# A change to a kernel

A Trainium2 kernel in Tile for eight cores. Each change is traced through the code before it is run; then its result is given, and at the end why.

## The inputs

From the reference program:

~~~python
kernel_name = 'mk_metaformer_d1_conv_nchw512_c7bd1d'
~~~

The reference program's inputs, by name, type and shape, before any split over the cores:

~~~text
x: bfloat16 [8, 512, 32, 32]
L0_conv_Wq: bfloat16 [512, 512]
L0_conv_bq: bfloat16 [512]
L0_conv_Wk: bfloat16 [512, 512]
L0_conv_bk: bfloat16 [512]
L0_conv_Wv: bfloat16 [512, 512]
L0_conv_bv: bfloat16 [512]
L0_conv_Wo: bfloat16 [512, 512]
L0_conv_bo: bfloat16 [512]
L0_ffn_Wa: bfloat16 [3, 160, 160]
L0_ffn_ba: bfloat16 [3, 160]
L0_ffn_Ws: bfloat16 [3, 160, 160]
L0_ffn_bs: bfloat16 [3, 160]
~~~

## The kernel

This version passes the check below. Parts that the changes do not touch are left out, as marked.

~~~python
# ... lines 1 to 4 stand in the diff
BF = mybir.dt.bfloat16
FP16 = mybir.dt.float16
I32 = mybir.dt.int32
AF = mybir.ActivationFunctionType
ALU = mybir.AluOpType
AX = mybir.AxisListType
ENG = mybir.EngineType
MAGIC = 12582912.0
RC_LO, RC_HI = 1e-25, 1e28
CORES = ("core_a", "core_b", "hbm")
CT_ORDER = [0, 2, 3, 1]
# ... lines 16 to 24 left out
def kernel(tc, ins, outs):
    nc = tc.nc
    with (
        tc.sbuf_pool(name="keep", bufs=1) as keep,
        tc.sbuf_pool(name="work", bufs=2) as work,
        tc.psum_pool(name="ps_s", bufs=2) as ps_s,
        tc.psum_pool(name="ps_o", bufs=2) as ps_o,
        tc.psum_pool(name="ps_m", bufs=2) as ps_m,
    ):
        every = [keep.tile([128, 7, 4, 512], BF, name=f"every{p}") for p in range(2)]
        early_cm = tc.sbuf_pool(name="early", bufs=1)
        with tc.collective(
            replica_groups=[list(range(8))], shared_outs=[e[:] for e in every], sems=6
        ) as cc:
            with tc.manual_schedule(engines={ENG.PE}):
                _body(tc, nc, ins, outs, keep, work, ps_s, ps_o, ps_m, every, cc, early_cm)
def _body(tc, nc, ins, outs, keep, work, ps_s, ps_o, ps_m, every, cc, early_cm):
    early = early_cm.__enter__()
    nc.scalar.preload_act_table_set("natural_log_exp_and_others")
    x = keep.tile([128, 4, 1024], BF, name="x")
    xd = ins["x"][0].rearrange("(t p) h w -> p t (h w)", p=128)
    for t in range(4):
# ... lines 47 to 53 stand in the diff
    brow = keep.tile([1, 2, 512], BF, name="brow")
    nc.gpsimd.dma_start(out=brow[:, 0, :], in_=ins["L0_conv_bv"].rearrange("(o c) -> o c", o=1))
# ... lines 56 to 103 stand in the diff
        for ot in range(4):
            nc.tensor.transpose(p[:, ot, :], wnat[n][:, ot, 128 * ct:128 * ct + 128], ident[:])
        dst = wT[n][:, ct, :].rearrange("p (a b) -> p a b", a=4)
        if on_act:
            nc.scalar.activation(dst, p[:], AF.Copy)
        else:
            nc.vector.tensor_copy(dst, p[:])
    bv_rep = keep.tile([128, 512], F32, name="bv_rep")
    bo_rep = keep.tile([128, 512], F32, name="bo_rep")
    xb = keep.tile([128, 4, 1024], BF, name="xb")
    def bias_rows(i):
        p = ps_m.tile([128, 512], F32, name="p", tag="m")
        nc.tensor.matmul(p[:], lhsT=ones1[:], rhs=brow[:, i, :], start=True, stop=True)
        nc.scalar.activation((bv_rep, bo_rep)[i][:], p[:], AF.Copy)
        if i == 1:
            for t in range(4):
# ... lines 120 to 151 stand in the diff
            nc.tensor.matmul(p[:], lhsT=xn[:, t, 128 * kt:128 * kt + 128], rhs=wT["Wv"][:, t, :], start=t == 0, stop=t == 3)
        nc.vector.tensor_tensor(out=v[:, kt, :, 0:64], in0=p[:].rearrange("p (h d) -> p h d", h=8),
                                in1=bv_rep[:].rearrange("p (h d) -> p h d", h=8), op=ALU.add)
# ... lines 155 to 172 stand in the diff
        if h == 0:
            on_of[par, hp] = work.tile([128, 2, 2, 2, 64], BF, name="on")
        on = on_of[par, hp]
        ov = o[:, 0:260].rearrange("p (t e) -> p t e", e=65)
        rc = rc_all[:, 4 * par + hp, 4 * h:4 * h + 4]
        nc.vector.reciprocal(rc, ov[:, :, 64])
        nc.vector.tensor_tensor(
            out=on[:, h].rearrange("p c j d -> p j c d"),
            in0=ov[:, :, 0:64].rearrange("p (j c) d -> p j c d", j=2),
            in1=rc.rearrange("p (j c) -> p j c", j=2).unsqueeze(3).to_broadcast([128, 2, 2, 64]),
            op=ALU.mult)
    def transpose_o(par, hp):
        on = on_of[par, hp]
        p = ps_m.tile([128, 4, 128], BF, name="p", tag="m")
# ... lines 187 to 198 stand in the diff
    def values(o, hp, h, kt, pt):
        for t in range(4):
            nc.tensor.matmul(o[:, 65 * t:65 * t + 65], lhsT=pt[:, h, 128 * t:128 * t + 128],
                             rhs=v[:, kt, 2 * hp + h, :], start=kt == 0 and t == 0, stop=kt == 7 and t == 3,
                             skip_group_check=True)
    def attention(groups, fillers, before):
        pts = {}
        o = {}
        for i in range(len(groups) + 1):
            for f in before.get(i, ()):
                f()
            if i < len(groups):
                par, hp, kt = groups[i]
                pts[i] = [scores(par, hp, kt), scores(par, hp, kt + 1)]
            fill = list(fillers.get(i, ()))
# ... lines 214 to 216 left out
            if i > 0:
                par, hp, kt = groups[i - 1]
                for h in range(2):
                    if kt == 0:
                        o[h] = ps_o.tile([128, 512], F32, name="o", tag="o")
                    for d in range(2):
                        values(o[h], hp, h, kt + d, pts[i - 1][d])
                    if kt == 6:
                        normalize(par, hp, h, o[h])
            for f in fill[half:]:
                f()
    flag = [keep.tile([1, 1], I32, name=f"flag{par}") for par in range(2)]
    def check_sums(par):
        rcs = rc_all[:, 4 * par:4 * par + 4, :]
        inside = work.tile([128, 4, 8], F32, name="inside")
        nc.vector.tensor_scalar(inside[:], rcs, RC_LO, RC_HI, op0=ALU.max, op1=ALU.min)
        nc.vector.tensor_tensor(out=inside[:], in0=inside[:], in1=rcs, op=ALU.is_equal)
        low = work.tile([128, 1], BF, name="low")
# ... lines 235 to 253 stand in the diff
                    nc.vector.tensor_scalar(top[:], top[:], -0.125, None, op0=ALU.mult)
                    nc.scalar.activation(pr, s[:], AF.Exp, bias=top[:], scale=0.125)
                    p = ps_m.tile([128, 8, 128], BF, name="p", tag="m")
                    for kt in range(8):
                        nc.tensor.transpose(p[:, kt, :], pr[:, kt // 4, 128 * (kt % 4):128 * (kt % 4) + 128], ident[:])
# ... lines 259 to 269 stand in the diff
    w1T = keep.tile([128, 3, 128], BF, name="w1T")
    w2T = keep.tile([128, 3, 3, 128], BF, name="w2T")
    w3T = keep.tile([128, 3, 4], BF, name="w3T")
    for tl in (nat1, nat2, nat3):
        nc.gpsimd.memset(tl[:], 0.0)
    for i, (wn, bn) in enumerate((("Wa", "ba"), ("Ws", "bs"))):
        w, b = ins["L0_ffn_" + wn], ins["L0_ffn_" + bn]
        col = lambda l, lo, hi: b[l, lo:hi].rearrange("(p o) -> p o", o=1)
# ... lines 278 to 283 left out
        q.dma_start(out=nat2[:, i, 128 * i:128 * i + 128], in_=w[1, 0:128, 0:128])
        q.dma_start(out=nat2[:, i, r:r + 32], in_=w[1, 0:128, 128:160])
        q.dma_start(out=nat2[:, i, 320:321], in_=col(1, 0, 128))
        q.dma_start(out=nat2[32 * i:32 * i + 32, 2, 128 * i:128 * i + 128], in_=w[1, 128:160, 0:128])
        q.dma_start(out=nat2[32 * i:32 * i + 32, 2, r:r + 32], in_=w[1, 128:160, 128:160])
        q.dma_start(out=nat2[32 * i:32 * i + 32, 2, 320:321], in_=col(1, 128, 160))
        q.dma_start(out=nat3[2 * i:2 * i + 2, 128 * i:128 * i + 128], in_=w[2, 100:102, 0:128])
        q.dma_start(out=nat3[2 * i:2 * i + 2, r:r + 32], in_=w[2, 100:102, 128:160])
# ... lines 292 to 297 stand in the diff
        p = ps_m.tile([128, 3, 128], BF, name="p", tag="m")
        if u == 0:
            for i in range(3):
                nc.tensor.transpose(p[:, i, :], nat1[:, i, :], ident[:])
            nc.vector.tensor_copy(w1T[:], p[:])
        elif u < 4:
            for ot in range(3):
                nc.tensor.transpose(p[:, ot, :], nat2[:, ot, 128 * (u - 1):128 * u], ident[:])
            nc.vector.tensor_copy(w2T[:, u - 1], p[:])
        else:
# ... lines 308 to 414 stand in the diff
        nc.vector.tensor_tensor(out=tmp[:], in0=f[:, :, 0], in1=msk[:, :, 0], op=ALU.subtract)
        nc.vector.tensor_tensor(out=msk[:, :, 1], in0=tmp[:], in1=f[:, :, 2], op=ALU.mult)
        act1 = late.tile([128, 4], F32, name="act1")
        nc.vector.tensor_tensor(out=act1[:], in0=msk[:, :, 0], in1=msk[:, :, 1], op=ALU.add)
        act2 = late.tile([128, 4], F32, name="act2")
        nc.vector.tensor_scalar(act2[:], act1[:], 2.0, None, op0=ALU.mult)
        yield
        h1 = late.tile([128, 3, 2, 512], BF, name="h1")
        h2 = late.tile([128, 3, 2, 512], BF, name="h2")
        def relu(dst, src, k):
            if k % 2 == 0:
# ... lines 426 to 438 stand in the diff
                relu(h1[:, o, s, :], ph[s], s)
# ... lines 440 to 452 stand in the diff
                    nc.tensor.matmul(py[:, k, s, :], lhsT=h2[:, d, s, 128 * k:128 * k + 128], rhs=w3T[:, d, :],
                                     start=k == 0 and s == 0 and d == 0, stop=k == 3 and s == 1 and d == 2, skip_group_check=True)
        ya = late.tile([128, 2, 4, 2, 2], F32, name="ya")
        for n in range(2):
            nc.vector.tensor_tensor(out=ya[:, n], in0=py[:, :, :, 2 * n:2 * n + 2],
                                    in1=msk[:, :, n].unsqueeze(2).unsqueeze(3).to_broadcast([128, 4, 2, 2]), op=ALU.mult)
        y = late.tile([128, 4, 2, 2], F32, name="y")
        nc.vector.tensor_tensor(out=y[:], in0=ya[:, 0], in1=ya[:, 1], op=ALU.add)
        rr = late.tile([128, 4, 2], F32, name="rr")
        nc.vector.tensor_scalar(rr[:], y[:, :, :, 0], 0.0, 15.0, op0=ALU.max, op1=ALU.min)
        rm_ = late.tile([128, 4, 2], F32, name="rm_")
        nc.vector.tensor_scalar(rm_[:], rr[:], MAGIC, None, op0=ALU.add)
        oh = late.tile([128, 4, 33], BF, name="oh")
        eq = late.tile([128, 4, 2, 16], F32, name="eq")
        nc.vector.tensor_tensor(out=eq[:], in0=rm_[:].unsqueeze(3).to_broadcast([128, 4, 2, 16]),
                                in1=iota[:].unsqueeze(1).unsqueeze(1).to_broadcast([128, 4, 2, 16]), op=ALU.is_equal)
        nc.vector.tensor_tensor(out=oh[:, :, 0:32], in0=eq[:].rearrange("p k s i -> p k (s i)"),
# ... lines 470 to 482 stand in the diff
            cores = chip_cores(arm)
            if r == 0 and par == 0 and 0 in parts:
                cc.wait_entry_barrier(synchronizes=[e[:] for e in every])
            for part in parts:
                sem = cc.sems[3 * par + part]
                if r != 0:
                    info = get_peer_info(arm.pa, cores[0])
                    for lo, hi, p0, p1 in PIECES[part]:
# ... lines 491 to 549 stand in the diff
        for hp in range(4):
# ... lines 551 to 596 stand in the diff
    send(1, (0, 1, 2))
    late_cm.__exit__(None, None, None)
~~~

## The check

Each version is built for the chip and then run in the instruction-level simulator with its race detector on. The run must end, and the outputs must be finite and agree with the reference within bounds. A version can fail by a data race, a semaphore race, a deadlock, NaN or inf, wrong values, a read of memory that it has not written, or a refusal by the build. The simulator fills memory that was never written with NaN and refuses most reads of bytes that still belong to an earlier tile. Tile gives a tile its slot at its first write; tiles of one tag take their slots in the order in which the code first writes them, while other ready work may be reordered; a deadlock over slots is found when the kernel is built.

## Change 1, to the kernel above

~~~diff
--- before.py
+++ after.py
@@ -1,4 +1,4 @@
-from concourse import mybir
+from concourse import bass, mybir
 from concourse.kernels.custom_comms.operand import get_peer_info
 from concourse.masks import make_identity
 F32 = mybir.dt.float32
@@ -47,7 +47,9 @@
         nc.sync.dma_start(out=x[:, t, :], in_=xd[:, t, :])
     wnat = {}
     for n in ("Wq", "Wk", "Wv", "Wo"):
-        wnat[n] = (keep if n == 'Wo' else early).tile([128, 4, 512], BF, name=f"nat{n}")
+        wnat[n] = (keep if n == "Wo" else early).tile([128, 4, 512], BF, name=f"nat{n}")
+        if n == "Wo":
+            continue
         nc.sync.dma_start(out=wnat[n][:], in_=ins["L0_conv_" + n][:, :].rearrange("(t p) c -> p t c", p=128))
     bq = keep.tile([128, 4], BF, name="bq")
     nc.gpsimd.dma_start(out=bq[:], in_=ins["L0_conv_bq"].rearrange("(t p) -> p t", p=128))
@@ -56,48 +58,70 @@
     nc.gpsimd.dma_start(out=brow[:, 1, :], in_=ins["L0_conv_bo"].rearrange("(o c) -> o c", o=1))
     ident = keep.tile([128, 128], BF, name="ident")
     make_identity(nc, ident[:])
-    mean_w = keep.tile([128, 128], BF, name="mean_w")
-    nc.vector.memset(mean_w[:], 1.0 / 512)
+    ident16 = keep.tile([128, 128], FP16, name="ident16")
+    nc.vector.tensor_copy(ident16[:], ident[:])
+    mean_c = keep.tile([128, 1], BF, name="mean_c")
+    nc.vector.memset(mean_c[:], 1.0 / 512)
     est_w = keep.tile([128, 128], BF, name="est_w")
-    nc.vector.memset(est_w[:], 1.0 / 256)
+    nc.vector.memset(est_w[:], -1.35 * 0.125 / 256)
     ones1 = keep.tile([1, 128], BF, name="ones1")
     nc.vector.memset(ones1[:], 1.0)
     ones_p = keep.tile([128, 1], BF, name="ones_p")
     nc.vector.memset(ones_p[:], 1.0)
-    eps6 = keep.tile([128, 1], F32, name="eps6")
-    nc.vector.memset(eps6[:], 1e-6)
-    eps5 = keep.tile([128, 1], F32, name="eps5")
-    nc.vector.memset(eps5[:], 1e-5)
+    warm_src = keep.tile([128, 512], BF, name="warm_src")
+    nc.vector.memset(warm_src[:], 0.0)
+    def keep_warm(p, n):
+        for i in range(n):
+            nc.tensor.matmul(p, lhsT=warm_src[:, 0:128], rhs=warm_src[:], start=True, stop=True)
+    def moments(sp, k0, n, veps, eps):
+        nc.vector.tensor_tensor(out=veps, in0=sp[:, k0:k0 + n, 0], in1=sp[:, k0:k0 + n, 0], op=ALU.mult)
+        nc.vector.tensor_tensor(out=veps, in0=sp[:, k0:k0 + n, 1], in1=veps, op=ALU.subtract)
+        nc.vector.tensor_scalar(veps, veps, 0.0, eps, op0=ALU.max, op1=ALU.add)
+    def repeat_rows(dst, rows, lo, n, width):
+        for i in range(n):
+            nc.tensor.matmul(dst[:, i // 4, 128 * (i % 4):128 * (i % 4) + 128],
+                             lhsT=ident16[0:width, lo + i:lo + i + 1].to_broadcast([width, 128]), rhs=rows,
+                             start=i % 4 == 0, stop=i % 4 == 3, skip_group_check=True)
     warm = ps_m.tile([128, 512], F32, name="warm", tag="m")
-    warm_src = early.tile([128, 512], BF, name="warm_src")
-    nc.vector.memset(warm_src[:], 0.0)
-    for i in range(6):
-        nc.tensor.matmul(warm[:], lhsT=warm_src[:, 0:128], rhs=warm_src[:], start=True, stop=True)
+    keep_warm(warm[:], 8)
     xsq = early.tile([128, 4, 1024], BF, name="xsq")
     for t in range(4):
         nc.vector.tensor_tensor(out=xsq[:, t, :], in0=x[:, t, :], in1=x[:, t, :], op=ALU.mult)
     xn = keep.tile([128, 4, 1024], FP16, name="xn")
+    sp_x = ps_o.tile([128, 8, 2], F32, name="sp_x", tag="o")
+    for t in range(4):
+        for w, src in enumerate((x, xsq)):
+            for k in range(8):
+                nc.tensor.matmul(sp_x[:, k, w:w + 1], lhsT=src[:, t, 128 * k:128 * k + 128], rhs=mean_c[:],
+                                 start=t == 0 and w == 0 and k == 0, stop=t == 3 and w == 1 and k == 7, skip_group_check=True)
+    mv_x = early.tile([128, 8, 2], F32, name="mv_x")
+    nc.vector.tensor_copy(mv_x[:], sp_x[:])
+    veps_x = early.tile([128, 8], F32, name="veps_x")
+    moments(mv_x, 0, 8, veps_x[:], 1e-6)
+    mr_x = early.tile([128, 16], FP16, name="mr_x")
+    nc.vector.tensor_copy(mr_x[:, 0:8], mv_x[:, :, 0])
+    nc.scalar.activation(veps_x[:], veps_x[:], AF.Ln)
+    nc.scalar.activation(mr_x[:, 8:16], veps_x[:], AF.Exp, scale=-0.5)
+    keep_warm(warm[:], 2)
+    rows_ps = ps_o.tile([16, 128], FP16, name="rows_ps", tag="o")
+    nc.tensor.transpose(rows_ps[:], mr_x[:], ident16[:])
+    rows_x = early.tile([16, 128], FP16, name="rows_x")
+    nc.vector.tensor_copy(rows_x[:], rows_ps[:])
     m_ps = ps_s.tile([128, 2, 512], F32, name="m_ps", tag="s")
-    s_ps = ps_s.tile([128, 2, 512], F32, name="s_ps", tag="s")
-    for t in range(4):
-        for dst, src in ((m_ps, x), (s_ps, xsq)):
-            for n in range(2):
-                nc.tensor.matmul(dst[:, n, :], lhsT=mean_w[:], rhs=src[:, t, 512 * n:512 * n + 512], start=t == 0, stop=t == 3)
-    def normalize_x(n):
-        msq = early.tile([128, 512], F32, name="msq", bufs=2)
-        nc.scalar.activation(msq[:], m_ps[:, n, :], AF.Square)
-        var = early.tile([128, 512], F32, name="var", bufs=2)
-        nc.vector.tensor_tensor(out=var[:], in0=s_ps[:, n, :], in1=msq[:], op=ALU.subtract)
-        lnv = early.tile([128, 512], F32, name="lnv", bufs=2)
-        nc.scalar.activation(lnv[:], var[:], AF.Ln, bias=eps6[:])
-        rstd = early.tile([128, 512], F32, name="rstd", bufs=2)
-        nc.scalar.activation(rstd[:], lnv[:], AF.Exp, scale=-0.5)
-        mr = early.tile([128, 512], FP16, name="mr", bufs=2)
-        nc.vector.tensor_tensor(out=mr[:], in0=m_ps[:, n, :], in1=rstd[:], op=ALU.mult)
+    r_ps = ps_s.tile([128, 2, 512], F32, name="r_ps", tag="s")
+    m16 = early.tile([128, 2, 64, 8], FP16, name="m16")
+    r16 = early.tile([128, 2, 64, 8], FP16, name="r16")
+    def by_par(ap):
+        return ap.rearrange("p (cl par e) -> p par cl e", par=2, e=8)
+    def normalize_x(par):
+        for dst, src in ((m16, m_ps), (r16, r_ps)):
+            nc.scalar.activation(dst[:, par], by_par(src[:].rearrange("p a b -> p (a b)"))[:, par], AF.Copy)
         for t in range(4):
-            xr = early.tile([128, 512], FP16, name="xr", bufs=4)
-            nc.vector.tensor_tensor(out=xr[:], in0=x[:, t, 512 * n:512 * n + 512], in1=rstd[:], op=ALU.mult)
-            nc.vector.tensor_tensor(out=xn[:, t, 512 * n:512 * n + 512], in0=xr[:], in1=mr[:], op=ALU.subtract)
+            eng = nc.gpsimd if t == 3 else nc.vector
+            xc = early.tile([128, 64, 8], FP16, name="xc", bufs=4)
+            eng.tensor_tensor(out=xc[:], in0=by_par(x[:, t, :])[:, par], in1=m16[:, par], op=ALU.subtract)
+            eng.tensor_tensor(out=xn[:, t, 512 * par:512 * par + 512].rearrange("p (a b) -> p a b", b=8), in0=xc[:], in1=r16[:, par],
+                              op=ALU.mult)
     wT = {n: keep.tile([128, 4, 512], BF, name=f"t{n}") for n in ("Wq", "Wk", "Wv", "Wo")}
     def transpose_w(n, ct, on_act):
         p = ps_m.tile([128, 4, 128], BF, name="p", tag="m")
@@ -120,32 +144,30 @@
                 for n in range(2):
                     nc.gpsimd.tensor_tensor(out=xb[:, t, 512 * n:512 * n + 512], in0=x[:, t, 512 * n:512 * n + 512],
                                             in1=bo_rep[:], op=ALU.add)
-    qT = [keep.tile([128, 1024], FP16, name=f"qT{h}") for h in range(4)]
-    kT = [keep.tile([128, 1024], FP16, name=f"kT{h}") for h in range(4)]
+    qT = [keep.tile([128, 2048], FP16, name=f"qT{par}") for par in range(2)]
+    kT = keep.tile([128, 4096], FP16, name="kT")
     v = keep.tile([128, 8, 8, 65], BF, name="v")
     nc.gpsimd.memset(v[:, :, :, 64:65], 1.0)
-    def project_q(hp, n, on_act=False):
+    def project_q(hp, par, on_act=False):
         p = ps_m.tile([128, 512], F32, name="p", tag="m")
         for t in range(4):
-            nc.tensor.matmul(p[:], lhsT=wT["Wq"][:, t, 128 * hp:128 * hp + 128], rhs=xn[:, t, 512 * n:512 * n + 512],
+            nc.tensor.matmul(p[:], lhsT=wT["Wq"][:, t, 128 * hp:128 * hp + 128], rhs=xn[:, t, 512 * par:512 * par + 512],
                              start=t == 0, stop=t == 3)
-        src = p[:].rearrange("p (cl par j jp) -> p par cl j jp", par=2, j=4, jp=2)
-        dst = qT[hp][:].rearrange("p (par jp cl j) -> p par cl j jp", par=2, jp=2, j=4)
-        for par in range(2):
-            d, c = dst[:, par, 32 * n:32 * n + 32], src[:, par]
-            if on_act:
-                nc.scalar.activation(d, c, AF.Identity, bias=bq[:, hp:hp + 1])
-            else:
-                nc.vector.tensor_scalar(d, c, bq[:, hp:hp + 1], None, op0=ALU.add)
+        src = p[:].rearrange("p (cl a j) -> p cl a j", a=2, j=4)
+        dst = qT[par][:, 512 * hp:512 * hp + 512].rearrange("p (a cl j) -> p cl a j", a=2, j=4)
+        if on_act:
+            nc.scalar.activation(dst, src, AF.Identity, bias=bq[:, hp:hp + 1])
+        else:
+            nc.vector.tensor_scalar(dst, src, bq[:, hp:hp + 1], None, op0=ALU.add)
     def project_k(hp, n, on_act=False):
         p = ps_m.tile([128, 512], F32, name="p", tag="m")
         for t in range(4):
             nc.tensor.matmul(p[:], lhsT=wT["Wk"][:, t, 128 * hp:128 * hp + 128], rhs=xn[:, t, 512 * n:512 * n + 512],
                              start=t == 0, stop=t == 3)
         if on_act:
-            nc.scalar.activation(kT[hp][:, 512 * n:512 * n + 512], p[:], AF.Copy)
+            nc.scalar.activation(kT[:, 1024 * hp + 512 * n:1024 * hp + 512 * n + 512], p[:], AF.Copy)
         else:
-            nc.vector.tensor_copy(kT[hp][:, 512 * n:512 * n + 512], p[:])
+            nc.vector.tensor_copy(kT[:, 1024 * hp + 512 * n:1024 * hp + 512 * n + 512], p[:])
     def project_v(kt):
         p = ps_m.tile([128, 512], F32, name="p", tag="m")
         for t in range(4):
@@ -155,18 +177,18 @@
     shift = [keep.tile([128, 1], F32, name=f"shift{h}") for h in range(4)]
     rm = [keep.tile([128, 2], BF, name=f"rm{h}") for h in range(4)]
     def estimate_a(hp):
+        p = ps_m.tile([128, 2, 128], F32, name="p", tag="m")
         for h in range(2):
-            p = ps_m.tile([128, 128], F32, name="p", tag="m")
-            nc.tensor.matmul(p[:], lhsT=qT[hp][64 * h:64 * h + 64, 0:1024:8], rhs=kT[hp][64 * h:64 * h + 64, 0:1024:8],
+            rows = slice(64 * h, 64 * h + 64)
+            nc.tensor.matmul(p[:, h, :], lhsT=qT[0][rows, 512 * hp:512 * hp + 512:4], rhs=kT[rows, 1024 * hp:1024 * hp + 512:4],
                              start=True, stop=True)
-            nc.vector.tensor_reduce(rm[hp][:, h:h + 1], p[:], axis=AX.X, op=ALU.max)
+        nc.vector.tensor_reduce(rm[hp][:], p[:], axis=AX.X, op=ALU.max)
     def estimate_b(hp):
-        p2 = ps_m.tile([128, 2], F32, name="p2", tag="m")
-        nc.tensor.matmul(p2[:], lhsT=est_w[:], rhs=rm[hp][:], start=True, stop=True)
-        neg = work.tile([128, 1], F32, name="neg")
-        nc.vector.tensor_reduce(neg[:], p2[:], axis=AX.X, op=ALU.add)
-        nc.vector.tensor_scalar(shift[hp][:], neg[:], -1.35 * 0.125, None, op0=ALU.mult)
-    oT = [[keep.tile([128, 2, 64, 4], BF, name=f"oT{par}{hp}") for hp in range(4)] for par in range(2)]
+        p2 = ps_m.tile([128, 1], F32, name="p2", tag="m")
+        for h in range(2):
+            nc.tensor.matmul(p2[:], lhsT=est_w[:], rhs=rm[hp][:, h:h + 1], start=h == 0, stop=h == 1)
+        nc.vector.tensor_copy(shift[hp][:], p2[:])
+    oT = [keep.tile([128, 2048], BF, name=f"oT{par}") for par in range(2)]
     rc_all = keep.tile([128, 8, 8], F32, name="rc_all")
     on_of = {}
     def normalize(par, hp, h, o):
@@ -187,12 +209,12 @@
         for h in range(2):
             for c in range(2):
                 nc.tensor.transpose(p[:, 2 * h + c, :], on[:, h, c].rearrange("p j d -> p (j d)"), ident[:])
-        nc.vector.tensor_copy(oT[par][hp][:].rearrange("p h c j -> p (h c j)"), p[:].rearrange("p a b -> p (a b)"))
+        nc.vector.tensor_copy(oT[par][:, 512 * hp:512 * hp + 512], p[:].rearrange("p a b -> p (a b)"))
     def scores(par, hp, kt):
         s = ps_s.tile([128, 2, 512], F32, name="s", tag="s")
         for h in range(2):
-            nc.tensor.matmul(s[:, h, :], lhsT=kT[hp][64 * h:64 * h + 64, 128 * kt:128 * kt + 128],
-                             rhs=qT[hp][64 * h:64 * h + 64, 512 * par:512 * par + 512], start=True, stop=True)
+            nc.tensor.matmul(s[:, h, :], lhsT=kT[64 * h:64 * h + 64, 1024 * hp + 128 * kt:1024 * hp + 128 * kt + 128],
+                             rhs=qT[par][64 * h:64 * h + 64, 512 * hp:512 * hp + 512], start=True, stop=True)
         pt = work.tile([128, 2, 512], BF, name="pt", bufs=4)
         nc.scalar.activation(pt[:], s[:], AF.Exp, bias=shift[hp][:], scale=0.125)
         return pt
@@ -235,19 +257,22 @@
         nc.vector.tensor_reduce(low[:], inside[:].rearrange("p a b -> p (a b)"), axis=AX.X, op=ALU.min)
         n_ok = ps_m.tile([1, 1], F32, name="n_ok", tag="m")
         nc.tensor.matmul(n_ok[:], lhsT=low[:], rhs=ones_p[:], start=True, stop=True)
-        nc.vector.tensor_scalar(flag[par][:], n_ok[:], 127.5, None, op0=ALU.is_gt)
-    def attention_by_row_max(par, scratch):
+        nc.vector.tensor_scalar(flag[par][:], n_ok[:], 127.5, None, op0=ALU.is_lt)
+    def attention_by_row_max(par, scratch, scratch2):
         pr, ptx = scratch[:, 0:2, :], scratch[:, 2:4, :].rearrange("p a (b c) -> p (a b) c", c=128)
-        for hp in range(4):
-            on = work.tile([128, 2, 2, 2, 64], BF, name="on")
-            on_of[par, hp] = on
+        ks, qs = scratch2[:, 0:2, :].bitcast(FP16), scratch2[:, 2, 0:256].bitcast(FP16)
+        vf = v[:].rearrange("p k h e -> p k (h e)")
+        s = ps_s.tile([128, 2, 512], F32, name="s", tag="s")
+        with tc.For_i(0, 4, 1) as hp, tc.For_i(0, 2, 1) as c:
+            on = work.tile([128, 2, 2, 64], BF, name="onx", bufs=1)
+            nc.vector.tensor_copy(ks, kT[:, bass.ds(hp * 1024, 1024)].rearrange("p (a b) -> p a b", a=2))
+            for a in range(2):
+                nc.vector.tensor_copy(qs[:, 128 * a:128 * a + 128], qT[par][:, bass.ds(hp * 512 + c * 128 + 256 * a, 128)])
             for h in range(2):
                 rows = slice(64 * h, 64 * h + 64)
-                for qt in range(4):
-                    q0 = 512 * par + 128 * qt
-                    s = ps_s.tile([128, 2, 512], F32, name="s", tag="s")
+                for a in range(2):
                     for n in range(2):
-                        nc.tensor.matmul(s[:, n, :], lhsT=qT[hp][rows, q0:q0 + 128], rhs=kT[hp][rows, 512 * n:512 * n + 512],
+                        nc.tensor.matmul(s[:, n, :], lhsT=qs[rows, 128 * a:128 * a + 128], rhs=ks[rows, n, :],
                                          start=True, stop=True)
                     top = work.tile([128, 1], F32, name="top")
                     nc.vector.tensor_reduce(top[:], s[:].rearrange("p a b -> p (a b)"), axis=AX.X, op=ALU.max)
@@ -259,11 +284,15 @@
                     nc.vector.tensor_copy(ptx, p[:])
                     o = ps_m.tile([128, 65], F32, name="o", tag="m")
                     for kt in range(8):
-                        nc.tensor.matmul(o[:], lhsT=ptx[:, kt, :], rhs=v[:, kt, 2 * hp + h, :], start=kt == 0, stop=kt == 7)
+                        nc.tensor.matmul(o[:], lhsT=ptx[:, kt, :], rhs=vf[:, kt, bass.ds(hp * 130 + 65 * h, 65)],
+                                         start=kt == 0, stop=kt == 7)
                     rc = work.tile([128, 1], F32, name="rc")
                     nc.vector.reciprocal(rc[:], o[:, 64:65])
-                    nc.vector.tensor_scalar(on[:, h, qt % 2, qt // 2, :], o[:, 0:64], rc[:], None, op0=ALU.mult)
-            transpose_o(par, hp)
+                    nc.vector.tensor_scalar(on[:, h, a, :], o[:, 0:64], rc[:], None, op0=ALU.mult)
+            p = ps_m.tile([128, 2, 128], BF, name="p", tag="m")
+            for h in range(2):
+                nc.tensor.transpose(p[:, h, :], on[:, h].rearrange("p a d -> p (a d)"), ident[:])
+                nc.vector.tensor_copy(oT[par][:, bass.ds(hp * 512 + c * 128 + 256 * h, 128)], p[:, h, :])
     nat1 = keep.tile([128, 3, 128], BF, name="nat1")
     nat2 = keep.tile([128, 3, 384], BF, name="nat2")
     nat3 = keep.tile([4, 384], BF, name="nat3")
@@ -292,6 +321,10 @@
         q.dma_start(out=nat3[2 * i:2 * i + 2, 320:321], in_=col(2, 100, 102))
     nc.gpsimd.memset(nat1[64:65, 2, 37:38], 1.0)
     nc.gpsimd.memset(nat2[64:65, 2, 320:321], 1.0)
+    for t in range(4):
+        for a in range(2):
+            nc.sync.dma_start(out=wnat["Wo"][:, t, :].rearrange("p (j a d) -> p j a d", a=2, j=4)[:, :, a],
+                              in_=ins["L0_conv_Wo"][128 * t:128 * t + 128, 256 * a:256 * a + 256].rearrange("p (j d) -> p j d", j=4))
     for i in range(3):
         nc.gpsimd.tensor_copy(nat1[:, i, 64:102], nat1[:, i, 0:38])
     def ffn_weights(u):
@@ -308,107 +341,112 @@
             for i in range(3):
                 nc.tensor.transpose(p[:, i, 0:4], nat3[:, 128 * i:128 * i + 128], ident[0:4, 0:4])
             nc.vector.tensor_copy(w3T[:], p[:, :, 0:4])
-    fsel = keep.tile([128, 8], BF, name="fsel")
-    xsel = keep.tile([128, 2], BF, name="xsel")
-    nc.vector.tensor_copy(xsel[:], ident[:, 105:107])
-    nc.vector.memset(fsel[:, 7:8], 0.0)
-    nc.vector.tensor_copy(fsel[:, 4:7], ident[:, 0:3])
-    pw = keep.tile([128, 16], BF, name="pw")
+    pw = keep.tile([128, 4, 16], BF, name="pw")
     iota = keep.tile([128, 16], F32, name="iota")
     for i in range(16):
-        nc.gpsimd.memset(pw[:, i:i + 1], 2.0 ** -i)
+        nc.gpsimd.memset(pw[:, :, i:i + 1], 16.0 - i)
         nc.gpsimd.memset(iota[:, i:i + 1], MAGIC + i)
-    fprod = keep.tile([128, 4, 16], F32, name="fprod")
-    fsum = keep.tile([128, 4], F32, name="fsum")
-    nc.vector.tensor_tensor(out=fprod[:], in0=ident[:, 16:80].rearrange("p (g i) -> p g i", g=4),
-                            in1=pw[:].unsqueeze(1).to_broadcast([128, 4, 16]), op=ALU.mult)
-    nc.vector.tensor_reduce(fsum[:], fprod[:], axis=AX.X, op=ALU.add)
-    nc.vector.tensor_copy(fsel[:, 0:4].rearrange("p (s b) -> p s b", s=2), fsum[:].rearrange("p (b s) -> p s b", b=2))
     def project_out(par, hp):
         p = ps_m.tile([128, 512], F32, name="p", tag="m")
         for j in range(4):
-            nc.tensor.matmul(p[:], lhsT=oT[par][hp][:, :, :, j].rearrange("p h c -> p (h c)"), rhs=wT["Wo"][:, j, :],
+            nc.tensor.matmul(p[:], lhsT=oT[par][:, 512 * hp + j:512 * hp + 512:4], rhs=wT["Wo"][:, j, :],
                              start=j == 0, stop=j == 3)
         nc.vector.tensor_tensor(out=tt[par][:, hp, :], in0=p[:], in1=xb[:, hp, 512 * par:512 * par + 512], op=ALU.add)
         eng = nc.vector if par == 1 and hp == 3 else nc.gpsimd
         eng.tensor_tensor(out=tsq[par][:, hp, :], in0=tt[par][:, hp, :], in1=tt[par][:, hp, :], op=ALU.mult)
     st = {}
-    def psum(par, shape, dt, name):
+    def small_psum(par, shape, dt, name):
         if par == 1:
-            return ps_s.tile(shape, dt, name=name, tag="s")
+            return ps_o.tile(shape, dt, name=name, tag="o")
         return ps_m.tile(shape, dt, name=name, tag="m")
-    def stats_tiles(par):
-        if par == 1:
-            both = ps_s.tile([128, 2, 512], F32, name="both", tag="s")
-            st["pm", par], st["pq", par] = both[:, 0, :], both[:, 1, :]
-        else:
-            st["pm", par] = ps_m.tile([128, 512], F32, name="pm", tag="m")[:]
-            st["pq", par] = ps_m.tile([128, 512], F32, name="pq", tag="m")[:]
-    def stats(par, which, hps):
-        src = tt[par] if which == "pm" else tsq[par]
+    def first_tile(par):
+        p = ps_m.tile([128, 4, 128], BF, name="p", tag="m")
+        for k in range(4):
+            nc.tensor.transpose(p[:, k, :], tt[par][:, 0, 128 * k:128 * k + 128], ident[:])
+        nc.vector.tensor_copy(tT[par][:], p[:])
+    def token_stats(par, hps):
+        if ("sp", par) not in st:
+            if par == 1:
+                st["sp", par] = ps_s.tile([128, 4, 2], F32, name="sp", tag="s")
+            else:
+                st["sp", par] = ps_m.tile([128, 4, 2], F32, name="sp", tag="m")
+        sp = st["sp", par]
         for hp in hps:
-            nc.tensor.matmul(st[which, par], lhsT=mean_w[:], rhs=src[:, hp, :], start=hp == 0, stop=hp == 3, skip_group_check=True)
+            for w, src in enumerate((tt[par], tsq[par])):
+                for k in range(4):
+                    nc.tensor.matmul(sp[:, k, w:w + 1], lhsT=src[:, hp, 128 * k:128 * k + 128], rhs=mean_c[:],
+                                     start=hp == 0 and w == 0 and k == 0, stop=hp == 3 and w == 1 and k == 3, skip_group_check=True)
     def token_norm(par):
-        pm, pq = st["pm", par], st["pq", par]
-        rs = late.tile([128, 512], F32, name="rs2")
-        nc.scalar.activation(rs[:], pm, AF.Square)
-        nc.vector.tensor_tensor(out=rs[:], in0=pq, in1=rs[:], op=ALU.subtract)
-        nc.scalar.activation(rs[:], rs[:], AF.Ln, bias=eps5[:])
+        mv = late.tile([128, 4, 2], F32, name="mv")
+        nc.vector.tensor_copy(mv[:], st["sp", par][:])
+        veps = late.tile([128, 4], F32, name="veps")
+        moments(mv, 0, 4, veps[:], 1e-5)
+        rs = late.tile([128, 4], F32, name="rs")
+        nc.scalar.activation(rs[:], veps[:], AF.Ln)
         nc.scalar.activation(rs[:], rs[:], AF.Exp, scale=-0.5)
-        r1 = late.tile([128, 512], FP16, name="r1")
-        nc.scalar.activation(r1[:], rs[:], AF.Copy, bias=1.0)
-        mr = late.tile([128, 512], FP16, name="mr2")
-        nc.vector.tensor_tensor(out=mr[:], in0=pm, in1=rs[:], op=ALU.mult)
-        st["rs"], st["r1"], st["mr"] = rs, r1, mr
+        th = late.tile([128, 4], F32, name="th")
+        nc.vector.tensor_tensor(out=th[:], in0=veps[:], in1=rs[:], op=ALU.mult)
+        nc.vector.scalar_tensor_tensor(out=th[:], in0=th[:], scalar=0.5, in1=mv[:, :, 0], op0=ALU.mult, op1=ALU.add)
+        rw = late.tile([128, 8], FP16, name="rw")
+        nc.vector.tensor_scalar(rw[:, 0:4], rs[:], 1.0, None, op0=ALU.add)
+        mr = late.tile([128, 4], F32, name="mrt")
+        nc.vector.tensor_tensor(out=mr[:], in0=mv[:, :, 0], in1=rs[:], op=ALU.mult)
+        nc.vector.tensor_scalar(rw[:, 4:8], mr[:], -60000.0, 60000.0, op0=ALU.max, op1=ALU.min)
+        st["mv"], st["rs"], st["th"], st["rw"] = mv, rs, th, rw
     def features(par):
-        rs, mr = st["rs"], st["mr"]
-        t_ = tt[par]
-        xr = late.tile([128, 512], FP16, name="xr2")
-        nc.vector.tensor_tensor(out=xr[:], in0=t_[:, 0, :], in1=rs[:], op=ALU.mult)
-        xl = late.tile([128, 512], FP16, name="xl")
-        nc.vector.tensor_tensor(out=xl[:], in0=xr[:], in1=mr[:], op=ALU.subtract)
-        bits = late.tile([128, 512], BF, name="bits")
-        nc.vector.tensor_scalar(bits[:], xl[:], 0.5, None, op0=ALU.is_gt)
-        st["xl"], st["bits"] = xl, bits
-        feat = late.tile([128, 4, 128], BF, name="feat")
+        mv, rs, th, t0 = st["mv"], st["rs"], st["th"], tT[par]
+        wt = late.tile([128, 4, 64], BF, name="wt")
+        for k in range(4):
+            nc.vector.scalar_tensor_tensor(out=wt[:, k, :], in0=t0[:, k, 16:80], scalar=th[:, k:k + 1],
+                                           in1=pw[:].rearrange("p g i -> p (g i)"), op0=ALU.is_gt, op1=ALU.mult)
+        top = late.tile([128, 4, 4], F32, name="top4")
+        nc.vector.tensor_reduce(top[:].rearrange("p k (s b) -> p k b s", b=2),
+                                wt[:].rearrange("p k (b s i) -> p k b s i", b=2, i=16), axis=AX.X, op=ALU.max)
+        nib = late.tile([128, 4, 4], F32, name="nib")
+        nc.vector.tensor_scalar(nib[:], top[:], -1.0, 16.0, op0=ALU.mult, op1=ALU.add)
+        fv = st["feat", par][:].rearrange("p k (s c) -> p k s c", s=2)
+        fks = st["feat", par][:].rearrange("p k (s c) -> p (k s) c", s=2)
+        pairs = "p k (s b) -> p (k s) b"
+        nc.vector.scalar_tensor_tensor(out=fks[:, :, 0:2], in0=top[:].rearrange(pairs, b=2), scalar=0.0,
+                                       in1=nib[:].rearrange(pairs, b=2), op0=ALU.is_gt, op1=ALU.mult)
+        xv = late.tile([128, 4, 2], F32, name="xv")
+        nc.vector.tensor_tensor(out=xv[:], in0=t0[:, :, 105:107], in1=mv[:, :, 0:1].to_broadcast([128, 4, 2]), op=ALU.subtract)
+        nc.vector.tensor_tensor(out=fv[:, :, :, 35:37], in0=xv[:].unsqueeze(2).to_broadcast([128, 4, 2, 2]),
+                                in1=rs[:].unsqueeze(2).unsqueeze(3).to_broadcast([128, 4, 2, 2]), op=ALU.mult)
+    def empty_features(par):
+        feat = late.tile([128, 4, 128], BF, name="feat", bufs=1)
         nc.gpsimd.memset(feat[:], 0.0)
         nc.gpsimd.memset(feat[:, :, 37:38], 1.0)
         nc.gpsimd.memset(feat[:, :, 101:102], 1.0)
-        st["feat"] = feat
+        st["feat", par] = feat
+    def norm_rows(par):
+        p = small_psum(par, [8, 128], FP16, "p")
+        nc.tensor.transpose(p[:], st["rw"][:], ident16[:])
+        rows = late.tile([8, 128], FP16, name="rows")
+        nc.scalar.activation(rows[:], p[:], AF.Copy)
+        r1 = late.tile([128, 512], FP16, name="r1")
+        mr = late.tile([128, 512], FP16, name="mr2")
+        for i, dst in enumerate((r1, mr)):
+            pb = ps_m.tile([128, 1, 512], F32, name="pb", tag="m")
+            repeat_rows(pb, rows[:], 4 * i, 4, 8)
+            nc.scalar.activation(dst[:], pb[:, 0, :], AF.Copy)
+        st["r1"], st["mr"] = r1, mr
     def results(par):
         r1, mr = st["r1"], st["mr"]
-        t_ = tt[par]
-        nc.vector.tensor_tensor(out=fin[par][:, 0, :], in0=t_[:, 0, :], in1=st["xl"][:], op=ALU.add)
-        for slot, ct in list(enumerate(CT_ORDER))[1:]:
+        for slot, ct in enumerate(CT_ORDER):
+            eng = nc.gpsimd if slot == 3 else nc.vector
             c2 = late.tile([128, 512], BF, name="c2", bufs=2)
-            nc.vector.tensor_tensor(out=c2[:], in0=t_[:, ct, :], in1=r1[:], op=ALU.mult)
-            nc.vector.tensor_tensor(out=fin[par][:, slot, :], in0=c2[:], in1=mr[:], op=ALU.subtract)
+            eng.tensor_tensor(out=c2[:], in0=tt[par][:, ct, :], in1=r1[:], op=ALU.mult)
+            eng.tensor_tensor(out=fin[par][:, slot, :], in0=c2[:], in1=mr[:], op=ALU.subtract)
     def hidden(par):
-        feat, bits, xl = st["feat"], st["bits"], st["xl"]
-        pf = psum(par, [128, 4, 16], F32, "pf")
-        for k in range(4):
-            nc.tensor.matmul(pf[:, k, 0:8], lhsT=bits[:, 128 * k:128 * k + 128], rhs=fsel[:], start=k == 0, stop=False,
-                             skip_group_check=True)
-            nc.tensor.matmul(pf[:, k, 8:10], lhsT=xl[:, 128 * k:128 * k + 128], rhs=xsel[:], start=False, stop=k == 3,
-                             skip_group_check=True)
-        ex = late.tile([128, 4, 4], I32, name="ex")
-        nc.vector.tensor_scalar(ex[:], pf[:, :, 0:4].bitcast(I32), 23, None, op0=ALU.logical_shift_right)
-        nib = late.tile([128, 4, 4], F32, name="nib")
-        nc.vector.tensor_scalar(nib[:], ex[:], -1.0, 127.0, op0=ALU.mult, op1=ALU.add)
-        some = late.tile([128, 4, 4], F32, name="some")
-        nc.vector.tensor_scalar(some[:], nib[:], 100.0, None, op0=ALU.is_lt)
-        fv = feat[:].rearrange("p k (s c) -> p k s c", s=2)
-        nc.vector.tensor_tensor(out=fv[:, :, :, 0:2], in0=nib[:].rearrange("p k (s b) -> p k s b", s=2),
-                                in1=some[:].rearrange("p k (s b) -> p k s b", s=2), op=ALU.mult)
-        nc.vector.tensor_copy(fv[:, :, :, 35:37], pf[:, :, 8:10].unsqueeze(2).to_broadcast([128, 4, 2, 2]))
-        yield
-        pT = psum(par, [128, 4, 128], BF, "pT")
+        feat = st["feat", par]
+        pT = small_psum(par, [128, 4, 128], BF, "pT")
         for k in range(4):
             nc.tensor.transpose(pT[:, k, :], feat[:, k, :], ident[:])
         fT = late.tile([128, 512], BF, name="fT")
         nc.vector.tensor_copy(fT[:].rearrange("p (a b) -> p a b", a=4), pT[:])
         f = late.tile([128, 4, 3], F32, name="f")
-        nc.vector.tensor_copy(f[:], pf[:, :, 4:7])
+        nc.vector.tensor_tensor(out=f[:], in0=tT[par][:, :, 0:3], in1=st["th"][:].unsqueeze(2).to_broadcast([128, 4, 3]), op=ALU.is_gt)
         msk = late.tile([128, 4, 2], F32, name="msk")
         tmp = late.tile([128, 4], F32, name="tmp")
         nc.vector.tensor_tensor(out=msk[:, :, 0], in0=f[:, :, 0], in1=f[:, :, 1], op=ALU.mult)
@@ -426,13 +464,12 @@
                 nc.scalar.activation(dst, src, AF.Relu)
             else:
                 nc.vector.tensor_scalar(dst, src, 0.0, None, op0=ALU.max)
-        def hid_psum():
-            if par == 1:
-                two = ps_s.tile([128, 2, 512], F32, name="two", tag="s")
-                return [two[:, 0, :], two[:, 1, :]]
-            return [ps_m.tile([128, 512], F32, name="ph", tag="m")[:] for _ in range(2)]
+        def hid_psum(s):
+            if par == 1 and s == 1:
+                return ps_o.tile([128, 512], F32, name="ph", tag="o")[:]
+            return ps_m.tile([128, 512], F32, name="ph", tag="m")[:]
         for o in range(3):
-            ph = hid_psum()
+            ph = [hid_psum(s) for s in range(2)]
             for s in range(2):
                 nc.tensor.matmul(ph[s], lhsT=w1T[64 * s:64 * s + 64, o, :], rhs=fT[64 * s:64 * s + 64, :], start=True, stop=True)
             for s in range(2):
@@ -440,13 +477,13 @@
             yield
         for o in range(3):
             dts = [(0, 2), (1, 2), (0, 1, 2)][o]
-            ph = hid_psum()
             for s in range(2):
+                ph = hid_psum(s)
                 for d in dts:
-                    nc.tensor.matmul(ph[s], lhsT=w2T[:, d, o, :], rhs=h1[:, d, s, :], start=d == dts[0], stop=d == dts[-1])
-                relu(h2[:, o, s, :], ph[s], s)
+                    nc.tensor.matmul(ph, lhsT=w2T[:, d, o, :], rhs=h1[:, d, s, :], start=d == dts[0], stop=d == dts[-1])
+                relu(h2[:, o, s, :], ph, s)
                 yield
-        py = psum(par, [128, 4, 2, 4], F32, "py")
+        py = small_psum(par, [128, 4, 2, 4], F32, "py")
         for k in range(4):
             for s in range(2):
                 for d in range(3):
@@ -470,13 +507,13 @@
                                 in1=act2[:].unsqueeze(2).to_broadcast([128, 4, 32]), op=ALU.mult)
         nc.vector.scalar_tensor_tensor(out=oh[:, :, 32], in0=y[:, :, 1, 1], scalar=0.5, in1=act1[:], op0=ALU.is_gt, op1=ALU.mult)
         yield
-        pO = psum(par, [33, 4, 128], BF, "pO")
+        pO = small_psum(par, [33, 4, 128], BF, "pO")
         for k in range(4):
             nc.tensor.transpose(pO[:, k, :], oh[:, k, :], ident[:])
         f1 = fin[par][0:33, 3, :]
         nc.vector.tensor_tensor(out=f1, in0=pO[:].rearrange("p a b -> p (a b)"), in1=f1, op=ALU.add)
-    out_d = outs[0].rearrange("b (t p) h w -> b p t (h w)", p=128)
-    PIECES = [[(0, 2, 0, 128)], [(2, 3, 0, 128), (3, 4, 64, 128)], [(3, 4, 0, 64)]]
+    out_d = outs[0].rearrange("b (t p) h w -> p b t (h w)", p=128)
+    PIECES = [[(0, 2, 0, 128)], [(2, 3, 0, 128), (3, 4, 33, 128)], [(3, 4, 0, 33)]]
     def send(par, parts):
         for arm in tc.SwitchCoreId([ENG.Pool, ENG.SP]):
             r = arm.logical % 8
@@ -491,59 +528,78 @@
                         cc.remote_dma(every[par][p0:p1, r - 1, lo:hi, :], fin[par][p0:p1, lo:hi, :], remote_sem=sem,
                                       pid=info.peer_pid, routing_id=info.peer_routing_id, dma_engine_mask=info.peer_dma_mask)
                     continue
+                cols = slice(512 * par, 512 * par + 512)
+                for lo, hi, p0, p1 in PIECES[part]:
+                    for slot in range(lo, hi):
+                        nc.sync.dma_start(out=out_d[p0:p1, 0, CT_ORDER[slot], cols], in_=fin[par][p0:p1, slot, :])
                 n_sem = sum(bin(get_peer_info(cores[q], arm.pa).peer_dma_mask).count("1") for q in range(1, 8))
                 cc.wait_inc(sem, n_sem * len(PIECES[part]), acquire=[every[par][p0:p1, :, lo:hi, :] for lo, hi, p0, p1 in PIECES[part]])
-                for b in range(8):
-                    for lo, hi, p0, p1 in PIECES[part]:
-                        src = fin[par][p0:p1, lo:hi, :] if b == 0 else every[par][p0:p1, b - 1, lo:hi, :]
-                        cts = CT_ORDER[lo:hi]
-                        step = cts[1] - cts[0] if len(cts) > 1 else 1
-                        nc.sync.dma_start(out=out_d[b][p0:p1, cts[0]:cts[-1] + 1:step, 512 * par:512 * par + 512], in_=src)
+                for lo, hi, p0, p1 in PIECES[part]:
+                    for slot in range(lo, hi):
+                        nc.sync.dma_start(out=out_d[p0:p1, 1:8, CT_ORDER[slot], cols], in_=every[par][p0:p1, :, slot, :])
     def later(f, *args):
         return lambda: f(*args)
-    def hidden_of(par):
-        yield from hidden(par)
+    def add(i, *f):
+        fillers[i].append(later(*f))
+    def mend(par):
+        again = nc.values_load(flag[par][:], min_val=0, max_val=1)
+        with tc.If(again == 1):
+            attention_by_row_max(par, tsq[1], tt[1])
+            if par == 1:
+                for hp in range(4):
+                    project_out(1, hp)
+                first_tile(1)
+                token_stats(1, range(4))
+    repeat_rows(m_ps, rows_x[:], 0, 8, 16)
+    repeat_rows(r_ps, rows_x[:], 8, 8, 16)
     normalize_x(0)
     for ct in range(4):
-        transpose_w("Wq", ct, True)
+        transpose_w("Wq", ct, ct > 1)
     for ct in range(4):
         transpose_w("Wk", ct, True)
+    keep_warm(warm[:], 2)
+    project_k(0, 0, True)
     project_q(0, 0, True)
-    project_k(0, 0, True)
     normalize_x(1)
+    bias_rows(0)
     for ct in range(4):
         transpose_w("Wv", ct, True)
-    bias_rows(0)
+    estimate_a(0)
     project_v(0)
+    estimate_b(0)
     project_v(1)
-    project_q(0, 1, True)
-    project_k(0, 1, True)
     early_cm.__exit__(None, None, None)
     late_cm = tc.sbuf_pool(name="late", bufs=1, reuse_waits="tile")
     late = late_cm.__enter__()
     tt = [late.tile([128, 4, 512], BF, name=f"t{par}") for par in range(2)]
     tsq = [late.tile([128, 4, 512], BF, name=f"tsq{par}") for par in range(2)]
     fin = [late.tile([128, 4, 512], BF, name=f"fin{par}") for par in range(2)]
-    estimate_a(0)
-    estimate_b(0)
+    tT = [late.tile([128, 4, 128], BF, name=f"tT{par}") for par in range(2)]
     groups = [(par, hp, kt) for par in range(2) for hp in range(4) for kt in range(0, 8, 2)]
     fillers = {i: [] for i in range(len(groups) + 1)}
-    for i in range(3):
-        fillers[i] += [later(project_v, 2 + 2 * i), later(project_v, 3 + 2 * i)]
-    for hp in range(1, 4):
+    add(0, project_v, 2)
+    add(0, project_v, 3)
+    add(0, project_k, 0, 1)
+    add(1, project_v, 4)
+    add(1, project_v, 5)
+    add(2, project_v, 6)
+    add(2, project_v, 7)
+    add(2, project_q, 1, 0)
+    add(3, project_k, 1, 0)
+    add(3, estimate_a, 1)
+    add(3, estimate_b, 1)
+    add(4, project_k, 1, 1)
+    add(4, bias_rows, 1)
+    for hp in (2, 3):
         g = 4 * hp - 4
-        units = [later(project_q, hp, 0), later(project_k, hp, 0), later(project_q, hp, 1), later(project_k, hp, 1),
-                 later(estimate_a, hp), later(estimate_b, hp)]
-        at = [1, 2, 3, 3, 3, 3] if hp == 1 else [0, 1, 2, 2, 3, 3]
-        for u, d in zip(units, at):
-            fillers[g + d].append(u)
-    def add(i, *f):
-        fillers[i].append(later(*f))
-    hid0 = hidden_of(0)
-    step0 = lambda: next(hid0, None)
-    add(4, bias_rows, 1)
+        add(g + 1, project_q, hp, 0)
+        add(g + 2, project_k, hp, 0)
+        add(g + 3, estimate_a, hp)
+        add(g + 3, estimate_b, hp)
+        add(g + 4, project_k, hp, 1)
+    add(13, project_q, 0, 1)
     for j in range(4):
-        add(12 + j, transpose_w, "Wo", j, False)
+        add(11 + j, transpose_w, "Wo", j, False)
     for u in range(5):
         add(13 + u // 2, ffn_weights, u)
     for par in range(2):
@@ -551,46 +607,43 @@
             g = 16 * par + 4 * hp + 5
             if g <= len(groups):
                 fillers[g].insert(0, later(transpose_o, par, hp))
-    def mend(par):
-        v_ = nc.values_load(flag[par][:], min_val=0, max_val=1)
-        with tc.If(v_ == 1):
-            attention_by_row_max(par, tsq[1])
-            if par == 1:
-                for hp in range(4):
-                    project_out(1, hp)
-                stats_tiles(1)
-                stats(1, "pm", range(4))
-                stats(1, "pq", range(4))
-                token_norm(1)
     add(17, check_sums, 0)
     before = {18: [later(mend, 0)]}
-    for j in range(4):
-        add(18 + j // 2, project_out, 0, j)
-    add(20, stats_tiles, 0)
-    add(20, stats, 0, "pm", range(4))
-    add(20, stats, 0, "pq", range(4))
+    add(17, project_q, 1, 1)
+    add(18, project_out, 0, 0)
+    add(18, project_out, 0, 1)
+    add(19, project_out, 0, 2)
+    add(19, project_out, 0, 3)
+    add(20, first_tile, 0)
+    add(20, empty_features, 0)
+    add(20, token_stats, 0, range(4))
     add(20, token_norm, 0)
+    add(20, project_q, 2, 1)
     add(21, features, 0)
+    add(21, norm_rows, 0)
     add(21, results, 0)
-    add(21, send, 0, (0, 1))
-    add(21, project_out, 1, 0)
-    for g in (23, 24, 25, 25, 26, 26, 27, 27, 28, 28, 29, 30, 31):
+    hid0 = hidden(0)
+    step0 = lambda: next(hid0, None)
+    for g in (22, 23, 24, 24, 25, 25, 26, 27, 27, 28, 29, 30):
         add(g, step0)
-    add(25, project_out, 1, 1)
+    add(22, project_out, 1, 0)
+    add(23, project_q, 3, 1)
+    add(24, send, 0, (0, 1))
+    add(26, project_out, 1, 1)
+    add(28, first_tile, 1)
+    add(30, empty_features, 1)
     add(30, project_out, 1, 2)
     add(31, send, 0, (2,))
-    add(32, stats_tiles, 1)
-    add(32, stats, 1, "pm", range(3))
-    add(32, stats, 1, "pq", range(3))
+    add(32, token_stats, 1, range(3))
     attention(groups, fillers, before)
-    check_sums(1)
     transpose_o(1, 3)
     project_out(1, 3)
-    stats(1, "pm", (3,))
-    stats(1, "pq", (3,))
+    check_sums(1)
+    token_stats(1, (3,))
+    mend(1)
     token_norm(1)
-    mend(1)
     features(1)
+    norm_rows(1)
     results(1)
     for _ in hidden(1):
         pass
~~~

### Trace

1. The hunks, in order.
- Import of `bass`; the `Wo` load is skipped in the first loop.
- Setup: `ident16`, `mean_c`, rescaled `est_w`, `warm_src` moved to `keep`, and helpers `keep_warm`, `moments`, `repeat_rows`. Input statistics become `sp_x` and `rows_ps` (tag "o"), then `m_ps` and `r_ps` (tag "s"). `xn` becomes parity-major.
- `qT` per parity and `kT` as one tile; `project_q` and `project_k` re-indexed.
- `estimate_a/b`, `oT`, `transpose_o`, `scores` re-indexed.
- `flag` becomes `is_lt`; `attention_by_row_max` becomes two nested `For_i` with a second scratch.
- `Wo` is loaded with permuted columns; `pw` is 16-i; `fsel`/`xsel` are removed.
- Token statistics per token, `first_tile`, `features`, `norm_rows`, `results`.
- `hidden`: PSUM tags and one yield fewer.
- `PIECES` split at 33, output DMAs merged, schedule rewritten.

2. Input statistics. Who writes `sp_x[:, k, w]`? There are 4·2·8 = 64 matmuls, with `start` only at t=0, w=0, k=0. The first clears the bank's bits, and each other column's first matmul finds its bit clear and overwrites, then adds. The Trainium skill's PSUM page gives this as a working idiom for disjoint columns in one bank. Column (7,1) ends at t=3 with stop. `veps` is clamped at 0 before eps, so `Ln` sees at least 1e-6. No NaN source here.

3. `rows_ps` is [16,128] FP16, from `mr_x` [128,16] FP16 with an FP16 identity. Rows 0..7 are means and 8..15 are rstd. `repeat_rows(m_ps, rows_x, 0, 8, 16)`: i=0 writes bank 0 columns 0..127 with start; i=3 stops; i=4 starts bank 1; i=7 ends at column 511. `lhsT` is a column of `ident16` broadcast, so out[m,n]=rows[i,n]. `r_ps` takes rows 8..15. Both sums are right, and every column is written before `normalize_x` reads it.

4. Does `warm` block the tag "m"? It holds one of two slots until the last `keep_warm(warm[:], 2)`, after eight `transpose_w` tiles. Those tiles are each copied out by ACT or DVE without needing `warm`, and slots come from a free pool, so they can pass one after another through the other slot. The pool has no more than one other live tile there. That costs overlap and forms no cycle.

5. `by_par`: 1024 = 64·2·8, and `[:, par]` gives [128,64,8]. `xn` column 512par+8cl+e holds token 16cl+8par+e. K and V both read `xn` in this order, so keys and values stay matched. The GpSimd share (t==3) reads `x`, `m16`, `r16`, all SBUF, so the PSUM ban is kept.

6. Query order. `src` is (cl a j), so e = 4a+j; before it was 2j+jp. The destination is 256a+4cl+j. Query tile t is 2a + (cl//32), matching `normalize`'s `(j c)`. After the transpose, partitions are (a d) and columns are h, cl, j. `oT[par][:, 512*hp + j:512*hp + 512:4]` gives 128 columns (h cl). The matching Wo input channel is 256a+64j+d in tile j, partition 64a+d. The new DMA puts Wo column 256a+64j+d at `(j a d)` = 128j+64a+d. Exact agreement. `wnat["Wo"]` is written before its transposes at 11..14.

7. Are operands ready? Group 2 (kt=4) needs `project_k(0,1)`, filled at 0. Values at i=4 need v 6 and 7, filled at 2. Group 4 needs q(1,0) at 2, and k(1,0) and the estimates at 3; group 6 needs k(1,1) at 4. hp=2: 5, 6, 7, 8 against groups 8 and 10. hp=3: 9..12 against 12 and 14. Parity 1: q at 13, 17, 20, 23 against groups 16, 20, 24, 28. All precede.

8. `estimate_b`: two matmuls accumulate `rm` columns into [128,1], with the factor folded into `est_w`; the sum equals the old one. `is_lt` with `again == 1` mends only when the count of good rows is under 128, which is the meaning of `check_sums`.

9. Mending. `scratch2` is `tt[1]`, `scratch` is `tsq[1]`. At 18 neither is live, as `project_out(1, 0)` comes at 22. In `mend(1)` both are rewritten by `project_out(1, hp)`, then `first_tile` and `token_stats` repeat, starting `sp` anew. `sp` holds one "s" slot and `s` the other; "m" holds at most two. Head offset 130hp+65h equals 65(2hp+h); `oT` offset 512hp+128c+256h agrees with step 6. How the builder treats `s`, made outside the loops and first written inside, is not printed; its two slots suffice.

10. Features. th = 0.5·veps·rs + mean, so t>th equals the old xl>0.5. `pw` gives 16-i, the maximum marks the first set bit, nib = i, and top>0 gates it. `tensor_reduce` reads p,k,b,s,i: four free dimensions, within the 4-D layout of the SBUF page. `top`'s view sends (b s) to (s b), and `fks` takes b as column. `fv` columns 35:37 use three free dimensions. `feat` is cleared at 20 before `features` at 21; parity 1's clear at 30 follows the last read, in hidden's first step at 22.

11. `norm_rows`: rw [128,8] is transposed to [8,128]; `pb` gets four blocks from rows 4i..4i+3, start at the first. r1 is 1+rs, at most 318, safe in FP16. `results` computes t·(1+rs) − mean·rs for all slots, as before.

12. Yields in `hidden`: 1 + 3 + 6 + 1 = 11, so 12 `next` calls; the list has 12, the last at 30. `send(0, (2,))` is at 31, after `f1`.

13. Sends. `f1` writes partitions 0..32 of slot 3; piece 1 sends 33..127, piece 2 sends 0..32. No byte is both sent early and written late. The semaphore expectation is n_sem·2 for part 1 and n_sem·1 for the others, as before. Does a 95- or 33-partition transfer still post one increment per masked engine? The formula counts mask bits and pieces only; `remote_dma`'s split is not printed, so this stays a small risk. Merged DMAs: source and destination are both [p,7,512]; every shard is covered, and shard 0 from `fin`.

14. Parity 1 PSUM at the tail: `ph[0]` in "m", `ph[1]` in "o", two slots each, released by `relu`. `py` and `pO` in "o" follow.

15. No fault follows from the printed lines. The riskiest new access is the permuted read of `oT` against `wT["Wo"]`, closed by the `(j a d)` load. Remaining doubt lies in the nested loops' build and the uneven pieces' semaphore count. The forecast is that the run ends with correct values.

Verdict before the run: it passes the check (chance of passing: 75 in 100).

### Result

The version failed with a data race.

~~~text
concourse.bass_interp.WorkerRaceCondition: Worker process crashed during simulation: 1 (exit code 1), 2 (exit code 1), 3 (exit code 1), 4 (exit code 1), 5 (exit code 1), 6 (exit code 1), 7 (exit code 1), 8 (exit code 1)
Worker 1 raised bass_rust.PsumBankConflict: PSUM bank conflict (core 0): PE WRITE(p_494) and the earlier PE WRITE(p_494) both use PSUM bank 7, partitions 0-31, and nothing orders them: the earlier instruction is PE instruction #302 and engine PE is only synchronized with PE instructions through #292. PSUM collision: two Tensor Engine matmuls from different row tiles (stationary operands at SBUF partitions 0 and 64, tiling mode 64x128) write the same PSUM bank quadrant (partitions 0-127 and 0-127) without ordering. The PE array runs different row tiles of one tiling mode concurrently; on trn2 t [cut]
Prior Instruction I-495 :  PE Matmult wait:S[Activation_88]>=18 out=[dt.float32@p_494_set:[[256, 128], [1, 128]]] in=[dt.float16@kT_263_set:[[4096, 64], [4, 128]], dt.float16@qT0_261_set:[[2048, 64], [4, 128]]] start_tensor_calc=True stop_tensor_calc=True tile_size=(64, 128) tile_position=(0, 0) ldweights=False  layer=timed_kernel
Current Instruction I-496 :  PE Matmult out=[dt.float32@p_494_set+128:[[256, 128], [1, 128]]] in=[dt.float16@kT_263_set+262144:[[4096, 64], [4, 128]], dt.float16@qT0_261_set+131072:[[2048, 64], [4, 128]]] start_tensor_calc=True stop_tensor_calc=True tile_size=(64, 128) tile_position=(64, 0) ldweights=False  update:S[PE_88]+=2 layer=timed_kernel
Prior Instruction Traceback:
File "kernel.py", line 40, in kernel
_body(tc, nc, ins, outs, keep, work, ps_s, ps_o, ps_m, every, cc, early_cm)
File "kernel.py", line 567, in _body
estimate_a(0)
File "kernel.py", line 183, in estimate_a
nc.tensor.matmul(p[:, h, :], lhsT=qT[0][rows, 512 * hp:512 * hp + 
~~~

## Trying a fix

The message names two PE writes to `p_494`, bank 7. I-495 reads `kT` and `qT0` at partition 0. I-496 reads them at `+262144`, 64 rows of 4096, and `+131072`, 64 rows of 2048, so at partition 64. These are the h=0 and h=1 matmuls of `estimate_a(0)`. Change 1 moved `p` out of the loop as `[128, 2, 128]` F32: 1024 bytes, one bank for both halves. Only queue order stands between them, and different row tiles run concurrently. A repair can give each row tile its own bank, or a wait or an explicit drain. Tags "s", "o" and "m" already take 4+2+2 banks, so one `[128, 512]`-sized "m" slot per head is the fit. `scores` and `hidden` already use separate banks. In `attention_by_row_max`, reads of `s` order its rewrites. The message is cut after "on trn2 t".

~~~diff
--- before.py
+++ after.py
@@ -178,10 +178,10 @@
     rm = [keep.tile([128, 2], BF, name=f"rm{h}") for h in range(4)]
     def estimate_a(hp):
-        p = ps_m.tile([128, 2, 128], F32, name="p", tag="m")
         for h in range(2):
+            p = ps_m.tile([128, 128], F32, name="p", tag="m")
             rows = slice(64 * h, 64 * h + 64)
-            nc.tensor.matmul(p[:, h, :], lhsT=qT[0][rows, 512 * hp:512 * hp + 512:4], rhs=kT[rows, 1024 * hp:1024 * hp + 512:4],
+            nc.tensor.matmul(p[:], lhsT=qT[0][rows, 512 * hp:512 * hp + 512:4], rhs=kT[rows, 1024 * hp:1024 * hp + 512:4],
                              start=True, stop=True)
-        nc.vector.tensor_reduce(rm[hp][:], p[:], axis=AX.X, op=ALU.max)
+            nc.vector.tensor_reduce(rm[hp][:, h:h + 1], p[:], axis=AX.X, op=ALU.max)
     def estimate_b(hp):
         p2 = ps_m.tile([128, 1], F32, name="p2", tag="m")
~~~

Each head's matmul now writes its own "m" tile. Two live tiles lie in different banks, and a reused slot waits for the `tensor_reduce` that itself waited for the earlier matmul. `rm` gets the same two columns. No PSUM is added, and each tile is freed by its own reduction, so no slot cycle arises. The remaining risk is a fault that the early stop hid: the nested mending loops, the 33 and 95 partition pieces, or the feature values. Chance of passing: 77 in 100.

The patched version passed the check.

The run confirms that with one PSUM tile per head the detector finds no further conflict and the values stay within bounds; the patched version was not run on a chip. The patch cures the fault. It gives up the single reduction over both heads, so each call of `estimate_a` again has two reductions and two "m" tiles. The re-indexed operands and the rest of the change stay. No other printed place needs the same mend.

## Why change 1 failed

The deciding rule is in the message and in the Trainium skill's PSUM page: different row tiles may not write one bank at the same time, and software must order them. Queue order does not do so, and disjoint columns do not help. Before the change, each head had a tile of its own, so the two writes lay in different banks or, where a slot was reused, the second waited for the first head's reduction. A chip would be harmed: the PSUM page reports error 1004 for such pairs at four or more fp32 columns per matmul, and these have 128.

On a chip: not run.

The trace in hindsight. Step 7 is where the trace reached `estimate_a`, and it checked only readiness: "group 4 needs q(1,0) at 2, and k(1,0) and the estimates at 3". Step 8 looked at `estimate_b` and the flag. No step asked which bank and which row tile the two matmuls of `estimate_a` use. Step 1 listed the function as re-indexed only and so missed the merged tile.

The printed code showed it: the removed line had `p` inside `for h in range(2)`, and the added line hoists it. The kernel's `scores` also pairs rows 0 and 64, but writes `s[:, h, :]` of a `[128, 2, 512]` F32 tile, 2048 bytes per half, so each head has its own bank.

Step 2's bank-sharing was closed by accumulation bits, which do not cover row tiles. There it does no harm, since those matmuls use all 128 rows. Step 15 is false where it says "No fault follows from the printed lines"; its doubts lay on the nested loops' build and the uneven pieces' semaphore count, which the patched version keeps unchanged and passes with.

To carry over. When a change puts the outputs of matmuls from different row tiles, here stationary operands at partitions 0 and 64, into one PSUM tile, check in bytes whether they share a bank and a partition quadrant. If they do, and the matmuls run in one tiling mode, something beyond queue order must order them, such as a wait for a reader of the first output.
